# Equal two-block phases for the streamed multi-hot product, with finer loads and conversion steps in the second phase

A Trainium2 kernel in raw Bass, reviewed for correctness before it was run.

## The reference

~~~python
import numpy as np
import jax
import jax.numpy as jnp
def _softmax(x, axis=-1):
    return jax.nn.softmax(x, axis=axis)
def _gelu(x):
    return jax.nn.gelu(x, approximate=True)
def _silu(x):
    return jax.nn.silu(x)
def _sigmoid(x):
    return jax.nn.sigmoid(x)
def _layernorm(x, axis=-1, eps=1e-05):
    m = jnp.mean(x, axis=axis, keepdims=True)
    v = jnp.var(x, axis=axis, keepdims=True)
    return (x - m) / jnp.sqrt(v + eps)
def _scatter_add(tgt, idx, src, axis=0):
    return tgt.at[idx].add(src)
def _segment_sum(src, seg, n):
    return jax.ops.segment_sum(src, seg, n)
kernel_name = 'mk_rec_standalone_d1_rec_r8_082f31'
def setup_inputs(seed: int=0):
    np.random.seed(seed)
    _w = jnp.asarray
    def _rec_inputs():
        import jax
        import jax.numpy as jnp
        _rk = jax.random.key(seed)
        r_x = jax.random.randint(jax.random.fold_in(_rk, 1), (512, 10246), 0, 2, jnp.int32)
        return r_x
    r_x = _rec_inputs()
    def _L0_rec_setup():
        import jax, jax.numpy as jnp
        import numpy as np
        B = 2048
        D = 32
        def _mean_bag(multi_hot_f, W):
            out = multi_hot_f @ W.T
            return out / jnp.sum(multi_hot_f, axis=1, keepdims=True)
        key = jax.random.key(seed)
        ks = jax.random.split(key, 16)
        s = 0.02
        inp = {'x': jax.random.randint(ks[0], (B, 10246), 0, 2, dtype=jnp.int64) if jax.config.jax_enable_x64 else jax.random.randint(ks[0], (B, 10246), 0, 2, dtype=jnp.int32), 'emb_rate': jax.random.normal(ks[1], (6, D), jnp.float32) * s, 'W_genre': jax.random.normal(ks[2], (D, 25), jnp.float32) * s, 'W_director': jax.random.normal(ks[3], (D, 2186), jnp.float32) * s, 'W_actor': jax.random.normal(ks[4], (D, 8030), jnp.float32) * s, 'emb_gender': jax.random.normal(ks[5], (2, D), jnp.float32) * s, 'emb_age': jax.random.normal(ks[6], (7, D), jnp.float32) * s, 'emb_occ': jax.random.normal(ks[7], (21, D), jnp.float32) * s, 'emb_area': jax.random.normal(ks[8], (3402, D), jnp.float32) * s, 'W1': jax.random.normal(ks[9], (64, 8 * D), jnp.float32) * s, 'b1': jnp.zeros((64,), jnp.float32), 'W2': jax.random.normal(ks[10], (64, 64), jnp.float32) * s, 'b2': jnp.zeros((64,), jnp.float32), 'Wout': jax.random.normal(ks[11], (1, 64), jnp.float32) * s, 'bout': jnp.zeros((1,), jnp.float32)}
        return inp
    _L0_rec_all = _L0_rec_setup()
    _L0_rec_in = {k: v for k, v in _L0_rec_all.items() if k in ('emb_rate', 'W_genre', 'W_director', 'W_actor', 'emb_gender', 'emb_age', 'emb_occ', 'emb_area', 'W1', 'b1', 'W2', 'b2', 'Wout', 'bout')}
    del _L0_rec_all
    return {'r_x': r_x, 'L0_rec_emb_rate': _L0_rec_in['emb_rate'], 'L0_rec_W_genre': _L0_rec_in['W_genre'], 'L0_rec_W_director': _L0_rec_in['W_director'], 'L0_rec_W_actor': _L0_rec_in['W_actor'], 'L0_rec_emb_gender': _L0_rec_in['emb_gender'], 'L0_rec_emb_age': _L0_rec_in['emb_age'], 'L0_rec_emb_occ': _L0_rec_in['emb_occ'], 'L0_rec_emb_area': _L0_rec_in['emb_area'], 'L0_rec_W1': _L0_rec_in['W1'], 'L0_rec_b1': _L0_rec_in['b1'], 'L0_rec_W2': _L0_rec_in['W2'], 'L0_rec_b2': _L0_rec_in['b2'], 'L0_rec_Wout': _L0_rec_in['Wout'], 'L0_rec_bout': _L0_rec_in['bout']}
def reference(r_x, L0_rec_emb_rate, L0_rec_W_genre, L0_rec_W_director, L0_rec_W_actor, L0_rec_emb_gender, L0_rec_emb_age, L0_rec_emb_occ, L0_rec_emb_area, L0_rec_W1, L0_rec_b1, L0_rec_W2, L0_rec_b2, L0_rec_Wout, L0_rec_bout):
    import jax
    import jax.numpy as jnp
    def _L0_rec_ref(x, emb_rate, W_genre, W_director, W_actor, emb_gender, emb_age, emb_occ, emb_area, W1, b1, W2, b2, Wout, bout):
        import jax, jax.numpy as jnp
        import numpy as np
        B = 2048
        D = 32
        def _mean_bag(multi_hot_f, W):
            out = multi_hot_f @ W.T
            return out / jnp.sum(multi_hot_f, axis=1, keepdims=True)
        rate_idx = x[:, 0]
        genre = x[:, 1:26].astype(jnp.float32)
        director = x[:, 26:2212].astype(jnp.float32)
        actor = x[:, 2212:10242].astype(jnp.float32)
        gender_idx = x[:, 10242]
        age_idx = x[:, 10243]
        occ_idx = x[:, 10244]
        area_idx = x[:, 10245]
        item_emb = jnp.concatenate([emb_rate[rate_idx], _mean_bag(genre, W_genre), _mean_bag(director, W_director), _mean_bag(actor, W_actor)], axis=1)
        user_emb = jnp.concatenate([emb_gender[gender_idx], emb_age[age_idx], emb_occ[occ_idx], emb_area[area_idx]], axis=1)
        h = jnp.concatenate([item_emb, user_emb], axis=1)
        h = jax.nn.relu(h @ W1.T + b1)
        h = jax.nn.relu(h @ W2.T + b2)
        return h @ Wout.T + bout
    y = _L0_rec_ref(r_x, L0_rec_emb_rate, L0_rec_W_genre, L0_rec_W_director, L0_rec_W_actor, L0_rec_emb_gender, L0_rec_emb_age, L0_rec_emb_occ, L0_rec_emb_area, L0_rec_W1, L0_rec_b1, L0_rec_W2, L0_rec_b2, L0_rec_Wout, L0_rec_bout)
    return y
_drawn_inputs = setup_inputs
def setup_inputs(seed=0):
    import zlib
    import numpy as np
    out = dict(_drawn_inputs(seed))
    spreads = {'L0_rec_b1': (0.0, 0.1), 'L0_rec_b2': (0.0, 0.1)}
    factors = {'L0_rec_emb_rate': 5.955,
     'L0_rec_W_genre': 8.0,
     'L0_rec_W_director': 176.995,
     'L0_rec_W_actor': 200.0,
     'L0_rec_emb_gender': 3.702,
     'L0_rec_emb_age': 4.55,
     'L0_rec_emb_occ': 7.127,
     'L0_rec_emb_area': 6.097}
    for name, (base, spread) in spreads.items():
        noise = np.random.default_rng([zlib.crc32(name.encode()), seed]).standard_normal(out[name].shape)
        drawn = base * np.exp(spread * noise) if base else spread * noise
        out[name] = jnp.asarray(drawn.astype(out[name].dtype))
    for name, factor in factors.items():
        out[name] = (out[name] * factor).astype(out[name].dtype)
    return out
~~~

## The kernel before

This version passed the check below.

~~~python
import concourse.bass as bass
from concourse import mybir
from contextlib import ExitStack
P = 128
BATCH = 512
BLOCKS = BATCH // P
D = 32
HID = 64
BAG = D + 1
Z = HID + 1
GENRE, DIRECTOR, ACTOR = 25, 2186, 8030
AREA_ROWS = 3402
TABLES = (6, 2, 7, 21)
TROWS = sum(TABLES)
DIR_CHUNKS = DIRECTOR // P
DIR_REST = DIRECTOR - DIR_CHUNKS * P
ACT_CHUNKS = -(-ACTOR // P)
CHUNKS = 1 + DIR_CHUNKS + ACT_CHUNKS
STREAMED = CHUNKS - 1
GENRE_AT, TABLE_AT = 32, 64
PAIR = 2
assert STREAMED % PAIR == 0
A, B = 0, 1
PHASE_BLOCKS = (range(0, BLOCKS - 1), range(BLOCKS - 1, BLOCKS))
WIDTH = [len(b) * P for b in PHASE_BLOCKS]
FIRST = [b[0] * P for b in PHASE_BLOCKS]
X_AT = [BATCH, BATCH + STREAMED * WIDTH[A]]
X_COLS = BATCH + STREAMED * BATCH
SLOTS = 4
A_GROUP = 4
A_LOOPS = STREAMED // (A_GROUP * SLOTS)
A_BEFORE = 3
assert A_LOOPS * A_GROUP * SLOTS == STREAMED
B_LOADS = [16, 16, 16, 8, 8, 4, 4, 4, 2, 2]
assert sum(B_LOADS) == STREAMED
B_STEP = 4
B_STEPS = [min(B_STEP, n) for n in B_LOADS for _ in range(0, n, B_STEP)]
COLS = {}
_at = 0
for _name, _n in (("idx", 4), ("tables", P), ("w1_tables", HID), ("w1_area", HID), ("r_genre", Z),
                  ("r_director", Z), ("r_actor", Z), ("w2", Z), ("wout", Z)):
    COLS[_name] = (_at, _at + _n)
    _at += _n
PCOLS = _at
def chunk_at(phase, c):
    return X_AT[phase] + (c - 1) * WIDTH[phase]
def build(nc, x_rows, area_index, weights, params, emb_area, out):
    fp32 = mybir.dt.float32
    int32 = mybir.dt.int32
    ALU = mybir.AluOpType
    ACT = mybir.ActivationFunctionType
    with ExitStack() as ctx:
        def sb(name, shape, dt=fp32):
            return ctx.enter_context(nc.sbuf_tensor(name, shape, dt))
        def sem(name):
            return ctx.enter_context(nc.semaphore(name))
        x = sb("x", [P, X_COLS], fp32)
        x_int = x[:, :].bitcast(int32)
        w = sb("w", [P, CHUNKS * BAG])
        par = sb("par", [P, PCOLS])
        ident = sb("ident", [P, P])
        area_raw = sb("area_raw", [P, BLOCKS], int32)
        area_clamped = sb("area_clamped", [P, BLOCKS])
        area_wrap = sb("area_wrap", [P, BLOCKS])
        area_row = sb("area_row", [P, BLOCKS], int32)
        area_emb = sb("area_emb", [P, BLOCKS * D])
        area_t = sb("area_t", [BAG, BATCH])
        clamped = sb("clamped", [P, BATCH])
        is_row = sb("is_row", [P, BATCH])
        onehot = sb("onehot", [P, BATCH])
        table_t = sb("table_t", [P, BATCH])
        genre_sum = sb("genre_sum", [BAG, BATCH])
        director_sum = sb("director_sum", [P, BATCH])
        actor_sum = sb("actor_sum", [P, BATCH])
        recip = sb("recip", [P, 3, BLOCKS])
        h1 = sb("h1", [P, BLOCKS, HID])
        h1_t = sb("h1_t", [Z, BATCH])
        scored = sb("scored", [P, BLOCKS, Z])
        y = sb("y", [P, BLOCKS])
        bank = [ctx.enter_context(nc.psum_tensor(name, [P, BATCH], fp32)) for name in (
            "ps_actor_a", "ps_actor_b", "ps_director_a", "ps_director_b", "ps_genre", "ps_table", "ps_area", "ps_user")]
        ps_actor = bank[0:2]
        ps_director = bank[2:4]
        ps_genre, ps_table, ps_area, ps_user = bank[4:8]
        def blocks_of(t):
            return t[:, :].rearrange("p (c n) -> p c n", c=BLOCKS)
        ps_z = [blocks_of(ps_table), blocks_of(ps_user)]
        ps_h1 = [ps_genre, ps_area]
        ps_h2 = [blocks_of(ps_director[A]), blocks_of(ps_actor[A])]
        ps_user = blocks_of(ps_user)
        def col(name, rows=slice(0, P)):
            a, b = COLS[name]
            return par[rows, a:b]
        area_index_in = sem("area_index_in")
        params_in = sem("params_in")
        weights_in = [sem(f"weights_in{i}") for i in range(3)]
        mixed_in = sem("mixed_in")
        a_in = [sem(f"a_in{s}") for s in range(SLOTS)]
        b_in = [sem(f"b_in{i}") for i in range(len(B_LOADS))]
        x_float = sem("x_float")
        zeroed = sem("zeroed")
        ident_zero = sem("ident_zero")
        ident_ready = sem("ident_ready")
        area_step = sem("area_step")
        area_gathered = sem("area_gathered")
        hot_step = sem("hot_step")
        onehot_ready = sem("onehot_ready")
        table_picked = sem("table_picked")
        table_copied = sem("table_copied")
        area_turned = sem("area_turned")
        area_copied = sem("area_copied")
        user_done = sem("user_done")
        user_copied = sem("user_copied")
        genre_done = sem("genre_done")
        genre_copied = sem("genre_copied")
        director_done = sem("director_done")
        director_copied = sem("director_copied")
        actor_done = sem("actor_done")
        actor_copied = sem("actor_copied")
        z_done = [sem(f"z_done{bag}") for bag in range(3)]
        recip_done = [sem(f"recip_done{bag}") for bag in range(3)]
        mean_added = [sem(f"mean_added{bag}") for bag in range(3)]
        h1_turned = sem("h1_turned")
        h1_copied = sem("h1_copied")
        h2_done = sem("h2_done")
        scores_summed = sem("scores_summed")
        out_done = sem("out_done")
        W_PARTS = [0, 1 + DIR_CHUNKS, 1 + DIR_CHUNKS + ACT_CHUNKS // 2, CHUNKS]
        block = ctx.enter_context(nc.Block())
        @block.sync
        def _(sync):
            sync.dma_start(x_int[:, 0:BATCH], x_rows[:, 0:BATCH]).then_inc(mixed_in, 16)
            n = A_GROUP * WIDTH[A]
            for s in range(SLOTS):
                at = chunk_at(A, 1 + A_GROUP * s)
                sync.dma_start(x_int[:, at:at + n], x_rows[:, at:at + n]).then_inc(a_in[s], 16)
            with sync.Fori(1, A_LOOPS) as k:
                for s in range(SLOTS):
                    sync.wait_ge(a_in[s], k * 16)
                    at = k * (SLOTS * n) + chunk_at(A, 1 + A_GROUP * s)
                    sync.dma_start(x_int[:, bass.ds(at, n)], x_rows[:, bass.ds(at, n)]).then_inc(a_in[s], 16)
            c = 1
            for i, chunks in enumerate(B_LOADS):
                if i < SLOTS:
                    sync.wait_ge(a_in[i], A_LOOPS * 16)
                at, n = chunk_at(B, c), chunks * WIDTH[B]
                sync.dma_start(x_int[:, at:at + n], x_rows[:, at:at + n]).then_inc(b_in[i], 16)
                c += chunks
            sync.wait_ge(scores_summed, BLOCKS)
            sync.dma_start(out, y[:, :]).then_inc(out_done, 16)
            sync.wait_ge(out_done, 16)
        @block.scalar
        def _(act):
            act.dma_start(area_raw[:, :], area_index).then_inc(area_index_in, 16)
            act.dma_start(par[:, :], params).then_inc(params_in, 16)
            for i in range(3):
                a, b = W_PARTS[i] * BAG, W_PARTS[i + 1] * BAG
                act.dma_start(w[:, a:b], weights[:, a:b]).then_inc(weights_in[i], 16)
            act.wait_ge(table_picked, 1)
            nc.scalar.copy(table_t[:, :], ps_table[:, :]).then_inc(table_copied, 1)
            act.wait_ge(genre_done, 1)
            nc.scalar.copy(genre_sum[:, :], ps_genre[0:BAG, :]).then_inc(genre_copied, 1)
            act.wait_ge(area_turned, 1)
            nc.scalar.copy(area_t[0:D, :], ps_area[0:D, :]).then_inc(area_copied, 1)
            act.wait_ge(zeroed, 4)
            for phase in (A, B):
                cs = slice(FIRST[phase], FIRST[phase] + WIDTH[phase])
                act.wait_ge(director_done, phase + 1)
                for half in (0, 64):
                    nc.scalar.copy(director_sum[half:half + BAG, cs], ps_director[phase][half:half + BAG, 0:WIDTH[phase]])\
                        .then_inc(director_copied, 1)
                if phase == B:
                    act.wait_ge(h1_turned, 1)
                    nc.scalar.activation(h1_t[0:HID, 0:WIDTH[A]], ps_h1[A][0:HID, 0:WIDTH[A]], ACT.Relu)\
                        .then_inc(h1_copied, 1)
                act.wait_ge(actor_done, phase + 1)
                for half in (0, 64) if phase == A else (64,):
                    nc.scalar.copy(actor_sum[half:half + BAG, cs], ps_actor[phase][half:half + BAG, 0:WIDTH[phase]])\
                        .then_inc(actor_copied, 1)
            act.wait_ge(h1_turned, 2)
            nc.scalar.activation(h1_t[0:HID, FIRST[B]:BATCH], ps_h1[B][0:HID, 0:WIDTH[B]], ACT.Relu)\
                .then_inc(h1_copied, 1)
        @block.gpsimd
        def _(pool):
            pool.memset(ident[:, :], 0.0).then_inc(ident_zero, 1)
            pool.wait_ge(ident_zero, 1)
            pool.affine_select(out=ident[:, :], in_=ident[:, :], compare_op=ALU.not_equal, fill=1.0,
                               base=0, pattern=[[-1, P]], channel_multiplier=1).then_inc(ident_ready, 1)
            pool.memset(director_sum[:, :], 0.0).then_inc(zeroed, 1)
            pool.wait_ge(zeroed, 1)
            pool.memset(actor_sum[:, :], 0.0).then_inc(zeroed, 1)
            pool.wait_ge(zeroed, 2)
            pool.memset(area_t[D:D + 1, :], 1.0).then_inc(zeroed, 1)
            pool.wait_ge(zeroed, 3)
            pool.memset(h1_t[HID:HID + 1, :], 1.0).then_inc(zeroed, 1)
            pool.wait_ge(area_step, 3)
            for c in range(BLOCKS):
                pool.indirect_dma_start(area_emb[:, c * D:(c + 1) * D], None, emb_area,
                                        bass.IndirectOffsetOnAxis(ap=area_row[:, c:c + 1], axis=0))\
                    .then_inc(area_gathered, 16)
        @block.vector
        def _(dve):
            dve.wait_ge(area_index_in, 16)
            nc.vector.tensor_scalar(area_clamped[:, :], area_raw[:, :], float(-AREA_ROWS),
                                    float(AREA_ROWS - 1), ALU.max, ALU.min).then_inc(area_step, 1)
            dve.wait_ge(area_step, 1)
            nc.vector.tensor_scalar(area_wrap[:, :], area_clamped[:, :], 0.0, float(AREA_ROWS),
                                    ALU.is_lt, ALU.mult).then_inc(area_step, 1)
            dve.wait_ge(area_step, 2)
            nc.vector.tensor_tensor(area_row[:, :], area_clamped[:, :], area_wrap[:, :],
                                    ALU.add).then_inc(area_step, 1)
            dve.wait_ge(mixed_in, 16)
            nc.vector.tensor_copy(x[:, 0:BATCH], x_int[:, 0:BATCH]).then_inc(x_float, 1)
            dve.wait_ge(params_in, 16)
            dve.wait_ge(x_float, 1)
            rows = slice(TABLE_AT, TABLE_AT + TROWS)
            nc.vector.tensor_scalar(clamped[rows, :], x[rows, 0:BATCH], par[rows, 0:1], par[rows, 1:2],
                                    ALU.max, ALU.min).then_inc(hot_step, 1)
            dve.wait_ge(hot_step, 1)
            nc.vector.tensor_scalar(is_row[rows, :], clamped[rows, :], par[rows, 2:3], None,
                                    ALU.is_equal).then_inc(hot_step, 1)
            dve.wait_ge(hot_step, 2)
            nc.vector.scalar_tensor_tensor(onehot[rows, :], clamped[rows, :], par[rows, 3:4], is_row[rows, :],
                                           ALU.is_equal, ALU.add).then_inc(onehot_ready, 1)
            def convert_a(first, end):
                with dve.Fori(first, end) as k:
                    for s in range(SLOTS):
                        dve.wait_ge(a_in[s], k * 16 + 16)
                        for j in range(0, A_GROUP, PAIR):
                            at = k * (SLOTS * A_GROUP * WIDTH[A]) + chunk_at(A, 1 + A_GROUP * s + j)
                            n = PAIR * WIDTH[A]
                            nc.vector.tensor_copy(x[:, bass.ds(at, n)], x_int[:, bass.ds(at, n)]).then_inc(x_float, 1)
            def convert_b(loads):
                for i in loads:
                    dve.wait_ge(b_in[i], 16)
                    first = 1 + sum(B_LOADS[:i])
                    for c in range(first, first + B_LOADS[i], B_STEP):
                        at, n = chunk_at(B, c), min(B_STEP, B_LOADS[i]) * WIDTH[B]
                        nc.vector.tensor_copy(x[:, at:at + n], x_int[:, at:at + n]).then_inc(x_float, 1)
            def add_mean(bag, blocks, ps):
                a, b = blocks[0], blocks[-1] + 1
                dve.wait_ge(z_done[bag], b)
                nc.vector.reciprocal(recip[:, bag, a:b], ps[:, a:b, HID]).then_inc(recip_done[bag], 1)
                dve.wait_ge(recip_done[bag], 1 if bag == 0 or a == 0 else 2)
                if bag:
                    dve.wait_ge(mean_added[bag - 1], b)
                else:
                    dve.wait_ge(user_copied, 1)
                for c in blocks:
                    nc.vector.scalar_tensor_tensor(h1[:, c, :], ps[:, c, 0:HID], recip[:, bag, c:c + 1],
                                                   h1[:, c, :], ALU.mult, ALU.add).then_inc(mean_added[bag], 1)
            def sum_scores(phase):
                dve.wait_ge(h2_done, phase + 1)
                for c in PHASE_BLOCKS[phase]:
                    nc.vector.scalar_tensor_tensor(scored[:, c, :], ps_h2[phase][:, c, 0:Z], 0.0, col("wout"),
                                                   ALU.max, ALU.mult, accum_out=y[:, c:c + 1]).then_inc(scores_summed, 1)
            convert_a(0, A_BEFORE)
            dve.wait_ge(user_done, 1)
            nc.vector.tensor_copy(h1[:, :, :], ps_user[:, :, 0:HID]).then_inc(user_copied, 1)
            add_mean(0, range(BLOCKS), ps_z[A])
            add_mean(1, PHASE_BLOCKS[A], ps_z[A])
            convert_a(A_BEFORE, A_LOOPS)
            convert_b(range(0, 1))
            add_mean(2, PHASE_BLOCKS[A], ps_z[A])
            convert_b(range(1, 2))
            add_mean(1, PHASE_BLOCKS[B], ps_z[B])
            convert_b(range(2, 3))
            sum_scores(A)
            convert_b(range(3, len(B_LOADS)))
            dve.wait_ge(actor_done, 2)
            dve.wait_ge(zeroed, 2)
            nc.vector.tensor_copy(actor_sum[0:BAG, FIRST[B]:BATCH], ps_actor[B][0:BAG, 0:WIDTH[B]])\
                .then_inc(actor_copied, 1)
            add_mean(2, PHASE_BLOCKS[B], ps_z[B])
            sum_scores(B)
        @block.tensor
        def _(pe):
            def mixed(rows):
                return w[rows, 0:BAG], x[rows, 0:BATCH]
            def bag_chunk(phase, c):
                half = 64 * (c % 2)
                director = c <= DIR_CHUNKS
                ps = (ps_director if director else ps_actor)[phase]
                first = c == 1 if director else c <= DIR_CHUNKS + PAIR
                last = c > DIR_CHUNKS - PAIR if director else c > CHUNKS - 1 - PAIR
                at = chunk_at(phase, c)
                done = nc.tensor.matmul(ps[half:half + BAG, 0:WIDTH[phase]], w[:, c * BAG:(c + 1) * BAG],
                                        x[:, at:at + WIDTH[phase]], start=first, stop=last)
                if c == DIR_CHUNKS:
                    done.then_inc(director_done, 1)
                if c == CHUNKS - 1:
                    done.then_inc(actor_done, 1)
            pe.wait_ge(weights_in[0], 16)
            pe.wait_ge(x_float, 1)
            wt, xt = mixed(slice(GENRE_AT, GENRE_AT + 32))
            nc.tensor.matmul(ps_genre[0:BAG, :], wt, xt, start=True, stop=True).then_inc(genre_done, 1)
            wt, xt = mixed(slice(0, 32))
            for phase in (A, B):
                nc.tensor.matmul(ps_director[phase][0:BAG, 0:WIDTH[phase]], wt,
                                 xt[:, FIRST[phase]:FIRST[phase] + WIDTH[phase]], start=True, stop=False)
            pe.wait_ge(onehot_ready, 1)
            pe.wait_ge(params_in, 16)
            rows = slice(TABLE_AT, TABLE_AT + TROWS)
            nc.tensor.matmul(ps_table[:, :], col("tables", rows), onehot[rows, :],
                             start=True, stop=True).then_inc(table_picked, 1)
            def turn_area():
                pe.wait_ge(area_gathered, 16 * BLOCKS)
                pe.wait_ge(ident_ready, 1)
                for c in range(BLOCKS):
                    last = nc.tensor.transpose(ps_area[0:D, c * P:(c + 1) * P],
                                               area_emb[:, c * D:(c + 1) * D], ident[:, :])
                last.then_inc(area_turned, 1)
            def user_layer_one():
                pe.wait_ge(area_copied, 1)
                pe.wait_ge(zeroed, 4)
                pe.wait_ge(table_copied, 1)
                for c in range(BLOCKS):
                    cs = slice(c * P, (c + 1) * P)
                    nc.tensor.matmul(ps_user[:, c, 0:HID], area_t[:, cs], col("w1_area", slice(0, BAG)),
                                     start=True, stop=False)
                    last = nc.tensor.matmul(ps_user[:, c, 0:HID], table_t[:, cs], col("w1_tables"),
                                            start=False, stop=True)
                last.then_inc(user_done, 1)
            def bag_layer_one(bag, blocks, ps, sums, rows, r):
                for c in blocks:
                    nc.tensor.matmul(ps[:, c, 0:Z], sums[rows, c * P:(c + 1) * P], col(r, rows),
                                     start=True, stop=True).then_inc(z_done[bag], 1)
            both = slice(0, 64 + BAG)
            def director_layer_one(phase):
                pe.wait_ge(director_copied, 2 * phase + 2)
                if phase == A:
                    pe.wait_ge(mean_added[0], BLOCKS)
                else:
                    pe.wait_ge(user_copied, 1)
                bag_layer_one(1, PHASE_BLOCKS[phase], ps_z[phase], director_sum, both, "r_director")
            def actor_layer_one(phase):
                pe.wait_ge(actor_copied, 2 * phase + 2)
                pe.wait_ge(mean_added[1], PHASE_BLOCKS[phase][-1] + 1)
                bag_layer_one(2, PHASE_BLOCKS[phase], ps_z[phase], actor_sum, both, "r_actor")
            def turn_layer_one(phase):
                for c in PHASE_BLOCKS[phase]:
                    pe.wait_ge(mean_added[2], c + 1)
                    at = c * P - FIRST[phase]
                    last = nc.tensor.transpose(ps_h1[phase][0:HID, at:at + P], h1[:, c, :], ident[:, :])
                last.then_inc(h1_turned, 1)
            def layer_two(phase):
                pe.wait_ge(h1_copied, phase + 1)
                for c in PHASE_BLOCKS[phase]:
                    last = nc.tensor.matmul(ps_h2[phase][:, c, 0:Z], h1_t[:, c * P:(c + 1) * P],
                                            col("w2", slice(0, Z)), start=True, stop=True)
                last.then_inc(h2_done, 1)
            for c in range(1, CHUNKS, PAIR):
                pe.wait_ge(x_float, 1 + (c + 1) // PAIR)
                for chunk in range(c, c + PAIR):
                    if chunk in W_PARTS[1:3]:
                        pe.wait_ge(weights_in[W_PARTS.index(chunk)], 16)
                    bag_chunk(A, chunk)
                if c // PAIR == 13:
                    turn_area()
                if c // PAIR == 17:
                    user_layer_one()
                    pe.wait_ge(genre_copied, 1)
                    bag_layer_one(0, range(BLOCKS), ps_z[A], genre_sum, slice(0, BAG), "r_genre")
                if c // PAIR == 21:
                    director_layer_one(A)
            step, ends = 0, []
            for n in B_STEPS:
                step += n
                ends.append(step)
            for c in range(1, CHUNKS, PAIR):
                behind = [i for i, end in enumerate(ends) if end >= c + PAIR - 1][0]
                pe.wait_ge(x_float, 1 + STREAMED // PAIR + behind + 1)
                for chunk in range(c, c + PAIR):
                    bag_chunk(B, chunk)
                if c // PAIR == 3:
                    actor_layer_one(A)
                if c // PAIR == 9:
                    turn_layer_one(A)
                if c // PAIR == 11:
                    director_layer_one(B)
                if c // PAIR == 15:
                    layer_two(A)
            actor_layer_one(B)
            turn_layer_one(B)
            layer_two(B)
def kernel(r_x, L0_rec_emb_rate, L0_rec_W_genre, L0_rec_W_director, L0_rec_W_actor, L0_rec_emb_gender,
           L0_rec_emb_age, L0_rec_emb_occ, L0_rec_emb_area, L0_rec_W1, L0_rec_b1, L0_rec_W2, L0_rec_b2,
           L0_rec_Wout, L0_rec_bout):
    import numpy as np
    import concourse.bacc as bacc
    from concourse import mybir
    from concourse.bass_utils import run_bass_kernel_spmd
    x = np.asarray(r_x)
    W1, W2 = np.asarray(L0_rec_W1), np.asarray(L0_rec_W2)
    xt = x.reshape(P, BLOCKS, x.shape[1]).transpose(2, 1, 0).reshape(x.shape[1], BATCH)
    d0, a0, u0 = 1 + GENRE, 1 + GENRE + DIRECTOR, 1 + GENRE + DIRECTOR + ACTOR
    rows = np.zeros((CHUNKS * P, BATCH), x.dtype)
    rows[0:DIR_REST] = xt[d0 + DIR_CHUNKS * P:a0]
    rows[GENRE_AT:GENRE_AT + GENRE] = xt[1:d0]
    at = TABLE_AT
    for n, source in zip(TABLES, (0, u0, u0 + 1, u0 + 2)):
        rows[at:at + n] = xt[source]
        at += n
    rows[P:P + DIR_CHUNKS * P] = xt[d0:d0 + DIR_CHUNKS * P]
    rows[P + DIR_CHUNKS * P:P + DIR_CHUNKS * P + ACTOR] = xt[a0:u0]
    rows = rows.reshape(CHUNKS, P, BATCH).transpose(1, 0, 2)
    x_rows = np.concatenate([rows[:, 0]] + [
        rows[:, 1:, FIRST[phase]:FIRST[phase] + WIDTH[phase]].reshape(P, STREAMED * WIDTH[phase])
        for phase in (A, B)], axis=1)
    wt = np.zeros((CHUNKS * P, BAG), W1.dtype)
    wt[:, D] = 1.0
    wd = np.asarray(L0_rec_W_director).T
    wt[0:DIR_REST, 0:D] = wd[DIR_CHUNKS * P:]
    wt[GENRE_AT:GENRE_AT + GENRE, 0:D] = np.asarray(L0_rec_W_genre).T
    wt[P:P + DIR_CHUNKS * P, 0:D] = wd[0:DIR_CHUNKS * P]
    wt[P + DIR_CHUNKS * P:P + DIR_CHUNKS * P + ACTOR, 0:D] = np.asarray(L0_rec_W_actor).T
    weights = np.ascontiguousarray(wt.reshape(CHUNKS, P, BAG).transpose(1, 0, 2)).reshape(P, CHUNKS * BAG)
    params = np.zeros((P, PCOLS), W1.dtype)
    def put(name, row, block):
        a = COLS[name][0]
        params[row:row + block.shape[0], a:a + block.shape[1]] = block
    tables = (L0_rec_emb_rate, L0_rec_emb_gender, L0_rec_emb_age, L0_rec_emb_occ)
    w1_at = (0, 4 * D, 5 * D, 6 * D)
    row = TABLE_AT
    for t, n in enumerate(TABLES):
        for j in range(n):
            params[row + j, 0:4] = (-n, n - 1, j, j - n)
        params[row:row + n, COLS["tables"][0] + t * D:COLS["tables"][0] + (t + 1) * D] = np.asarray(tables[t])
        put("w1_tables", t * D, W1[:, w1_at[t]:w1_at[t] + D].T)
        row += n
    put("w1_area", 0, W1[:, 7 * D:8 * D].T)
    put("w1_area", D, np.asarray(L0_rec_b1).reshape(1, HID))
    for name, block, halves in (("r_genre", 1, (0,)), ("r_director", 2, (0, 64)), ("r_actor", 3, (0, 64))):
        for half in halves:
            put(name, half, W1[:, block * D:(block + 1) * D].T)
            params[half + D, COLS[name][0] + HID] = 1.0
    put("w2", 0, W2.T)
    put("w2", HID, np.asarray(L0_rec_b2).reshape(1, HID))
    params[HID, COLS["w2"][1] - 1] = 1.0
    params[:, COLS["wout"][0]:COLS["wout"][1] - 1] = np.asarray(L0_rec_Wout)
    params[:, COLS["wout"][1] - 1] = np.asarray(L0_rec_bout)
    arrays = {
        "x_rows": x_rows,
        "area_index": np.ascontiguousarray(x[:, u0 + 3].reshape(P, BLOCKS)),
        "weights": weights,
        "params": params,
        "emb_area": np.ascontiguousarray(np.asarray(L0_rec_emb_area)),
    }
    nc = bacc.Bacc("TRN2", target_bir_lowering=False, num_devices=1)
    args = [nc.dram_tensor(name, a.shape, mybir.dt.from_np(a.dtype), kind="ExternalInput").ap()
            for name, a in arrays.items()]
    out = nc.dram_tensor("out", (P, BLOCKS), mybir.dt.float32, kind="ExternalOutput").ap()
    build(nc, *args, out)
    got = run_bass_kernel_spmd(nc, [arrays], core_ids=[0]).results[0]["out"]
    return got.reshape(BATCH, 1)
~~~

## The change

The batch was streamed as three blocks and then one block; it now goes as two equal phases of 256 columns. The second phase holds twice as many bytes per chunk, so its loads shrink to at most 8 chunks and its conversion step to 2 chunks, which keeps each piece close to its former size. The last loads taper to 2 chunks so that little work is left once the final bytes land. Everything derived from `WIDTH`, `FIRST` and `PHASE_BLOCKS` follows by itself.

~~~diff
--- before.py
+++ after.py
@@ -20,9 +20,9 @@
 GENRE_AT, TABLE_AT = 32, 64
 PAIR = 2
 assert STREAMED % PAIR == 0
 A, B = 0, 1
-PHASE_BLOCKS = (range(0, BLOCKS - 1), range(BLOCKS - 1, BLOCKS))
+PHASE_BLOCKS = (range(0, BLOCKS // 2), range(BLOCKS // 2, BLOCKS))
 WIDTH = [len(b) * P for b in PHASE_BLOCKS]
 FIRST = [b[0] * P for b in PHASE_BLOCKS]
 X_AT = [BATCH, BATCH + STREAMED * WIDTH[A]]
 X_COLS = BATCH + STREAMED * BATCH
@@ -30,11 +30,11 @@
 A_GROUP = 4
 A_LOOPS = STREAMED // (A_GROUP * SLOTS)
 A_BEFORE = 3
 assert A_LOOPS * A_GROUP * SLOTS == STREAMED
-B_LOADS = [16, 16, 16, 8, 8, 4, 4, 4, 2, 2]
+B_LOADS = [8, 8, 8, 8, 8, 8, 8, 8, 4, 4, 2, 2, 2, 2]
 assert sum(B_LOADS) == STREAMED
-B_STEP = 4
+B_STEP = 2
 B_STEPS = [min(B_STEP, n) for n in B_LOADS for _ in range(0, n, B_STEP)]
 COLS = {}
 _at = 0
 for _name, _n in (("idx", 4), ("tables", P), ("w1_tables", HID), ("w1_area", HID), ("r_genre", Z),
~~~

## The check

The check is the build for the chip, then a run in the instruction-level simulator with its race detector on. The run must end, and the outputs must be finite and agree with the reference within bounds. The ways it can end:

A. it passes
B. a data race: two accesses to the same memory (SBUF, PSUM or DRAM) that nothing orders, a PSUM bank conflict among them
C. a semaphore race: a wait that different increments can meet, or an increment or clear that is not ordered with a wait and can change what the wait sees
D. deadlock or hang: instructions wait on each other for ever, whether the build finds the cycle, the simulator stops, or the run times out
E. NaN or inf turns up in an output or on the way
F. wrong values: finite, but they differ from the reference by more than the check allows
G. a read of memory that was never written or still holds another tile's data, or an access out of bounds
H. the build refuses the kernel: no space, an operand or instruction that the hardware rules do not allow, or a check of the builder such as low-precision accumulation
I. the chip stops the program with an error

## The review, before the run

**Sizes.** There are 81 chunks, so `STREAMED` is 80. The new `B_LOADS` sums to 8·8 + 4·2 + 2·4 = 80, so the assert holds. `WIDTH` is [256, 256], `FIRST` is [0, 256], and `X_COLS` stays 41472 fp32 columns, so SBUF use is unchanged. `b_in` grows from 10 semaphores to 14. A matmul into 256 fp32 columns fits one PSUM bank.

**Layout.** The host packs `x_rows` by `FIRST` and `WIDTH`, and the device indexes with `chunk_at`, so both move together. `turn_layer_one` uses `at = c * P - FIRST[phase]`, which gives 0 and 128 in either phase. ScalarE reads `0:WIDTH[phase]`. Consistent.

**PSUM reuse.** `ps_table` is rewritten by bags 0, 1 and 2 behind `table_copied`, `mean_added[0]` ≥ 4 and `mean_added[1]` ≥ 2. `ps_user` is reused behind `user_copied`. `ps_genre` and `ps_area` are reused behind `genre_copied` and `area_copied`. The two `ps_h2` banks are reused behind `director_copied` and `actor_copied`. None of these orders depends on the split.

**Phase A counts.** `x_float` reaches 1 + 5·4·2 = 41 after phase A. `convert_a(0, A_BEFORE)` leaves it at 25. `director_layer_one(A)` sits at pair 21 and needs 1 + 22 = 23, so `add_mean(1, PHASE_BLOCKS[A], ...)` can be met.

**Phase B interleave, the least trusted place.** VectorE alternates `convert_b(range(...))`, indexed by load, with `add_mean` and `sum_scores`, which wait on TensorE. TensorE places its side by chunk pair (`c // PAIR == 3`, `9`, `11`, `15`). Neither set of numbers was edited, but the loads behind those indices shrank from 16 chunks to 8. With `B_STEP = 2`, `ends` is 2, 4, 6, …, and pair p waits for `x_float` ≥ 41 + p + 1.

- `convert_b(range(0, 1))` converts 8 chunks in 4 steps, giving 45. `add_mean(2, PHASE_BLOCKS[A], ...)` needs `actor_layer_one(A)` after pair 3, which needs 45. This is met with nothing to spare.
- `convert_b(range(1, 2))` converts 8 more chunks in 4 steps, giving 49. Next is `add_mean(1, PHASE_BLOCKS[B], ps_z[B])`, whose first act is `dve.wait_ge(z_done[bag], b)` with b = 4.
- `z_done[1]` stands at 2 from phase A. Its other two increments come from `director_layer_one(B)`, placed after pair 11. Pair 11 needs `x_float` ≥ 53.
- TensorE stops earlier, at pair 8 (c = 17): `behind` is 8, so it waits for `x_float` ≥ 1 + 40 + 9 = 50. Only 49 increments have been made.
- Only VectorE increments `x_float`, and the fiftieth lies in `convert_b(range(2, 3))`, after the wait in which VectorE is stuck.

So VectorE waits for `z_done[1]` = 4 and TensorE waits for `x_float` = 50, and each needs the other. ScalarE also stops: chunk 17 of phase B never runs, so `director_done` never reaches 2. SyncE stays at `scores_summed`.

No third engine breaks the ring. The DMAs do arrive, since `sync` holds only the first four B loads, and only on `a_in`, but arrival does not raise `x_float`.

In the old version the first two loads held 32 chunks, converted in 8 steps of 4, also giving 49. Pair 11 then needed only 41 + 6 = 47, so the same placement worked.

`sum_scores(A)` has the same fault behind it. `layer_two(A)` follows pair 15, which needs 32 chunks, while three loads now give 24.

**Earlier faults.** Each `a_in[s]` has one load in flight at a time, guarded by `sync.wait_ge(a_in[s], k * 16)`. Each `b_in` is used once. The one-row memsets and full-half copies are ordered by `zeroed` as before. No new race, uninitialised read or build rule appears before the stall. Numerics are unchanged apart from the split of columns.

Chances: A 2%, B 1%, C 1%, D 94%, E 0%, F 1%, G 0%, H 1%, I 0%.

Forecast: D

## The result

The version deadlocked.

~~~text
DeadlockException: Deadlock detected!
simulate(): machine quiescent with 46 timeline(s) still parked — deadlock:
  core 0 I-119: parked on SemWait { wait: SyncWait { sync_type: semaphore, id: 156, ant_name: Some("scores_summed"), wait_mode: sem_ge_imm, wait_value: Some(4), wait_reg: None }, receive_overhead_ns: 0 }
  core 0 I-142: parked on SemWait { wait: SyncWait { sync_type: semaphore, id: 140, ant_name: Some("director_done"), wait_mode: sem_ge_imm, wait_value: Some(2), wait_reg: None }, receive_overhead_ns: 8 }
  core 0 I-143: parked on DeviceAcquire { device: Engine { engine: Activation, component: WAIT_STAGE }, role: OTHER, parts: DeviceParts { mask: 65535, mode: 0 } }
  core 0 I-145: parked on DeviceAcquire { device: Engine { engine: Activation, component: WAIT_STAGE }, role: OTHER, parts: DeviceParts { mask: 65535, mode: 0 } }
  core 0 I-147: parked on DeviceAcquire { device: Engine { engine: Activation, component: WAIT_STAGE }, role: OTHER, parts: DeviceParts { mask: 65535, mode: 0 } }
  core 0 I-149: parked on DeviceAcquire { device: Engine { engine: Activation, component: WAIT_STAGE }, role: OTHER, parts: DeviceParts { mask: 65535, mode: 0 } }
  core 0 I-373: parked on SemWait { wait: SyncWait { sync_type: semaphore, id: 145, ant_name: Some("z_done1"), wait_mode: sem_ge_imm, wait_value: Some(4), wait_reg: None }, receive_overhead_ns: 7 }
  core 0 I-375: parked on DeviceAcquire { device: Engine { engine: DVE, component: WAIT_STAGE }, role: OTHER, parts: DeviceParts { mask: 65535, mode: 0 } }
  core 0 I-624: parked on DeviceAcquire { device: Engine { engine: PE, component: WAIT_STAGE }, role: OTHER, parts: DeviceParts { mask: 65535, mode: 0 } }
  core 0 I-624: parked on SemWait { wait: SyncWait { sync_type: semaphore, id: 124, ant_name: Some("x_float"), wait_mode: sem_ge_imm, wait_value: Some(50), wait_reg: None }, receive_overhead_ns: 29 }
  core 0 I-625: parked on DeviceAcquire { device: Engine { engine: PE, component: WAIT_STAGE }, role: OTHER, parts: DeviceParts { mask: 65535, mode: 0 } }
  core 0 I-627: parked on DeviceAcquire { device: Engine { engine: PE, component: WAIT_STAGE }, role: OTHER, parts: DeviceParts { mask: 65535, mode: 0 } }
  core 0 I-628: parked on DeviceAcquire { device: Engine { engine: PE, component: WAIT_STAGE }, role: OTHER, parts: DeviceParts { mask: 65535, mode: 0 } }
  core 0 I-630: parked on DeviceAcquire { device: Engine { engine: PE, component: WAIT_STAGE }, role: OTHER, parts: DeviceParts { mask: 65535, mode: 0 } }
[cut]
~~~

## The repair

A later version passed the same check. Against the failing version:

~~~diff
--- before.py
+++ after.py
@@ -260,13 +260,13 @@
             add_mean(0, range(BLOCKS), ps_z[A])
             add_mean(1, PHASE_BLOCKS[A], ps_z[A])
             convert_a(A_BEFORE, A_LOOPS)
-            convert_b(range(0, 1))
+            convert_b(range(0, 2))
             add_mean(2, PHASE_BLOCKS[A], ps_z[A])
-            convert_b(range(1, 2))
+            convert_b(range(2, 4))
             add_mean(1, PHASE_BLOCKS[B], ps_z[B])
-            convert_b(range(2, 3))
+            convert_b(range(4, 5))
             sum_scores(A)
-            convert_b(range(3, len(B_LOADS)))
+            convert_b(range(5, len(B_LOADS)))
             dve.wait_ge(actor_done, 2)
             dve.wait_ge(zeroed, 2)
             nc.vector.tensor_copy(actor_sum[0:BAG, FIRST[B]:BATCH], ps_actor[B][0:BAG, 0:WIDTH[B]])\
~~~

## Why

**The lines.** `B_LOADS = [16, 16, 16, 8, ...]` became `[8, 8, 8, 8, ...]`. VectorE names its phase B work by load index (`convert_b(range(0, 1))`, `range(1, 2)`, `range(2, 3)`). TensorE places the work VectorE then waits for by chunk pair (`c // PAIR == 3`, `11`, `15`). Neither list was edited, so halving a load halved what VectorE converts before each wait.

**VectorE's place.** Phase A leaves `x_float` at 1 + 5·4·2 = 41. `convert_b(range(0, 1))` and `convert_b(range(1, 2))` each convert 8 chunks in 4 steps of 2, giving 45 and then 49. The next line is `add_mean(1, PHASE_BLOCKS[B], ps_z[B])`, which waits for `z_done[1]` ≥ 4. The steps that would raise `x_float` further come after it.

**TensorE's place.** `z_done[1]` has 2 from phase A. The other two increments come from `director_layer_one(B)`, after pair 11, which needs 53. Before that stands pair 8 (chunks 17 and 18), where `behind` is 8 and the wait is 1 + 40 + 9 = 50.

So VectorE waits on work that TensorE does after pair 11, and TensorE waits at pair 8 on a conversion that VectorE does after its wait. The tool shows both: `z_done1` with `wait_value: Some(4)` and `x_float` with `wait_value: Some(50)`. Only these lines give those values. `director_done` at 2 and `scores_summed` at 4 are bystanders: chunk 17 of phase B never runs, so ScalarE starves, and VectorE never gets to `sum_scores`, so SyncE starves.

Chunks converted before each VectorE wait, against chunks TensorE must have consumed:

| Wait | needs | before | failing | repair |
|---|---|---|---|---|
| `add_mean(2, PHASE_BLOCKS[A], ...)` | 8 | 16 | 8 | 16 |
| `add_mean(1, PHASE_BLOCKS[B], ...)` | 24 | 32 | 16 | 32 |
| `sum_scores(A)` | 32 | 48 | 24 | 40 |

**The repair.** It renumbers the load ranges so that every row has 8 chunks to spare. This cures the fault: no wait is removed or loosened, and the conversions TensorE needs now stand ahead of the VectorE waits.

With `convert_b(range(0, 2))` ahead of it, `convert_b(range(2, 4))` brings the second row to 32 and removes the stall that was reported. The third row was a second shortage behind it: 24 chunks against 32 would have stalled at `sum_scores(A)`. That one was counted, not run. The repair has it at 40; the 32 already converted by then would have met the need exactly.

`range(0, 2)` restores slack at the first wait, which was met exactly. By the count, keeping `range(0, 1)` and using `range(1, 4)` would also work (not run). `range(5, len(B_LOADS))` keeps loads 3 and 4 from being converted twice.

**What has nothing to do with it.** The equal `PHASE_BLOCKS` do not enter the chunk counts that fail. `B_STEP = 2` does not either: with 4, 16 chunks give 45, and pair 8 would need 46 (not run).

**Not settled.** The listing is cut and prints wait values, not current ones, so 49 comes from the code.

## On a chip

It would hang on a chip too, because the two waits form a cycle in the program itself and no timing can break it. The Trainium skill's page "Debugging Trainium Hangs" names an unsatisfiable set of semaphore waits as a cause of kernel hangs. No chip run is shown.

## The review in hindsight

The review was right, down to the values: it predicted `z_done[1]` = 4 against `x_float` = 50, and the tool printed both. The step that decided it was noticing that VectorE's interleave is "indexed by load" while TensorE's goes by chunk pair, and that "the loads behind those indices shrank from 16 chunks to 8".

It then counted the increments up to each VectorE wait, and stopped at the first pair that TensorE could not pass (pair 8) and not at pair 11, where the needed work stands. It also checked that arriving DMAs do not raise `x_float`, which closes another way out. Its prediction that ScalarE would stop at `director_done` and SyncE at `scores_summed` matches the listing.

It also counted a second shortage at `sum_scores(A)`, which the run never reached. The repair moves that line's supply as well. No real flaw shows in its argument.

## What to carry to other kernels

When two engines interleave the same stream but mark their places in different units, such as load index on one and chunk pair on the other, a change to the size of one unit can move one side only. Convert both to one unit and, at each wait, compare what the waiting engine has already produced with what the other must consume before it can signal. Check every such wait and not just the first: here the first was met exactly, the second fell short by 8 chunks, and a third lay behind it.
